# A change to a kernel

A Trainium2 kernel in raw Bass. Each change is traced through the code before it is run; then its result is given, and at the end why.

## The inputs

From the reference program:

~~~python
kernel_name = 'mk_adaln_ffn_d1_seqx_r4_cf9f3c'
_drawn_inputs = setup_inputs
def setup_inputs(seed: int=0):
    np.random.seed(seed)
    _w = jnp.asarray
    def _rec_inputs():
        import jax
        import jax.numpy as jnp
        _rk = jax.random.key(seed)
        x = -0.000125 + 0.9999 * jax.random.normal(jax.random.fold_in(_rk, 1), (128, 64, 256), jnp.float32)
        _lenS = 64 - jax.random.randint(jax.random.fold_in(_rk, 7), (128,), 0, max(1, 64 // 4) + 1, jnp.int32)
        _lenS2 = 64 - jax.random.randint(jax.random.fold_in(_rk, 8), (128,), 0, max(1, 64 // 4) + 1, jnp.int32)
        cond_1024 = 0.00513981 + 1.0024 * jax.random.normal(jax.random.fold_in(_rk, 11), (128, 256), jnp.float32)
        return (x, cond_1024)
    x, cond_1024 = _rec_inputs()
    def _L0_cond_setup():
        import jax, jax.numpy as jnp
        import numpy as np
        IN_FEATURES = 256
        OUT_FEATURES = 256
        BATCH = 32
        SEQ = 256
        EPS = 1e-08
        key = jax.random.key(seed)
        k1, k2, k3 = jax.random.split(key, 3)
        Efou = jax.random.normal(k1, (BATCH, SEQ, IN_FEATURES), dtype=jnp.float32)
        y = jax.random.normal(k2, (BATCH, IN_FEATURES), dtype=jnp.float32)
        weight = jax.random.normal(k3, (IN_FEATURES, OUT_FEATURES), dtype=jnp.float32)
        return {'Efou': Efou, 'y': y, 'weight': weight}
    _L0_cond_all = _L0_cond_setup()
    _L0_cond_in = {k: v for k, v in _L0_cond_all.items() if k in ('weight',)}
    del _L0_cond_all
    def _L0_ffn_setup():
        import jax, jax.numpy as jnp
        import numpy as np
        TOP_K = 2
        CAP_FACTOR = 1.25
        def _gelu(x):
            return 0.5 * x * (1.0 + jnp.tanh(jnp.sqrt(2.0 / jnp.pi) * (x + 0.044715 * x ** 3)))
        key = jax.random.key(seed)
        ks = jax.random.split(key, 6)
        B, S, D, F, E = (4, 512, 256, 1024, 8)
        return {'hidden_states': jax.random.normal(ks[0], (B, S, D), dtype=jnp.float32), 'wr': jax.random.normal(ks[1], (E, D), dtype=jnp.float32) * 0.02, 'w1': jax.random.normal(ks[2], (E, D, F), dtype=jnp.float32) * 0.02, 'b1': jnp.zeros((E, F), dtype=jnp.float32), 'w2': jax.random.normal(ks[3], (E, F, D), dtype=jnp.float32) * 0.02, 'b2': jnp.zeros((E, D), dtype=jnp.float32)}
    _L0_ffn_all = _L0_ffn_setup()
    _L0_ffn_in = {k: v for k, v in _L0_ffn_all.items() if k in ('wr', 'w1', 'b1', 'w2', 'b2')}
    del _L0_ffn_all
    return {'x': x, 'cond_1024': cond_1024, 'L0_cond_weight': _L0_cond_in['weight'], 'L0_ffn_wr': _L0_ffn_in['wr'], 'L0_ffn_w1': _L0_ffn_in['w1'], 'L0_ffn_b1': _L0_ffn_in['b1'], 'L0_ffn_w2': _L0_ffn_in['w2'], 'L0_ffn_b2': _L0_ffn_in['b2']}
def setup_inputs(seed=0):
    import zlib
    import numpy as np
    out = dict(_drawn_inputs(seed))
    spreads = {'L0_ffn_b1': (0.0, 0.305), 'L0_ffn_b2': (0.0, 0.1)}
    factors = {}
    for name, (base, spread) in spreads.items():
        noise = np.random.default_rng([zlib.crc32(name.encode()), seed]).standard_normal(out[name].shape)
        drawn = base * np.exp(spread * noise) if base else spread * noise
        out[name] = jnp.asarray(drawn.astype(out[name].dtype))
    for name, factor in factors.items():
        out[name] = (out[name] * factor).astype(out[name].dtype)
    return out
~~~

## The kernel

This version passes the check below. Parts that the changes do not touch are left out, as marked.

~~~python
from contextlib import ExitStack
import numpy as np
import concourse.bass as bass
from concourse import mybir
F32 = mybir.dt.float32
F32R = mybir.dt.float32r
BF16 = mybir.dt.bfloat16
F16 = mybir.dt.float16
I32 = mybir.dt.int32
ALU = mybir.AluOpType
ACT = mybir.ActivationFunctionType
AX_X = mybir.AxisListType.X
P = 128
B, S, D = 128, 64, 256
E, F, TOP_K = 8, 1024, 2
T = B * S
CAP = max(8, int(max(1, T * TOP_K // E) * 1.25))
KC = D // P
FC = F // P
EPS = 1e-8
TILES = 4
# ... lines 22 to 32 stand in the diff
UPPER_AT = P + E
ROW = 2 * P + E
SUBS = 3
SLOTS = SUBS * P
BLOCKS = -(-CAP // SLOTS)
LEAST = 4
TILES_E = BLOCKS * SUBS
COLS = E * TILES_E
HALF = T // 2
MID = HALF // 2
LAG = 2
MAGIC = float(3 << 22)
RING = 4
H_BANKS = 3
OPEN = 2
assert ROWS == 512 and T % (4 * ROWS) == 0 and BLOCKS < 16 and LEAST * SLOTS <= CAP and COLS <= 256
WCOLS = KC * F
PIECE = 512
PIECES = 2 * WCOLS // PIECE
PAD = SUBS * P
NO_SLOT = float(1 << 16)
BIG = 3.0e38
assert COLS * P < NO_SLOT and MID <= 1 << 11 and SETS % 2 == 0
def build(nc, x, x_t, cond_t, w, wr_t, w1, b1_t, w2, b2, ident, tri, expert_low, slot_base, middle_ids, lanes,
# ... lines 57 to 59 left out
    x_copy = x.rearrange("b s d -> (b s d)").rearrange("(g q r) -> g q r", g=GROUPS, q=16)
# ... lines 61 to 63 left out
    with ExitStack() as ctx:
        def sb(name, shape, dt=F32):
            return ctx.enter_context(nc.sbuf_tensor("sb_" + name, shape, dt))
        def sem(name):
            return ctx.enter_context(nc.semaphore(name))
        bank = [ctx.enter_context(nc.psum_tensor(f"bank{i}", [P, 512], F32)) for i in range(8)]
# ... lines 70 to 77 left out
        lane_sb = sb("lanes", [P, COLS, TILES], F16)
        w_sb = sb("w", [P, KC, D])
        wsq_sb = sb("wsq", [P, KC, D])
        b1_sb = sb("b1", [P, E * FC])
        b2_sb = sb("b2", [P, E * D])
        warm_sb = sb("warm", [P, 1])
        b1_now = [sb(f"b1_now{u}", [P, FC]) for u in range(2)]
        empty_sb = sb("empty", [P, ROW])
        plan_sb = sb("plan_consts", [P, BLOCKS + (E + 1) * E])
        slot_sb = sb("slot_consts", [P, 3, TILES_E])
# ... lines 88 to 91 left out
        plan = sb("plan", [P, 2 * (E + 1)], I32)
        plan_f = sb("plan_f", [P, E + 1])
# ... lines 94 to 100 stand in the diff
        var_t = sb("var_t", [P, KC * B])
        root_t = sb("root_t", [P, KC * B])
        tmp_t = sb("tmp_t", [P, KC * B])
        d_t = sb("d_t", [P, KC, B])
        x_in = [sb(f"x{i}", [P, KC, ROWS]) for i in range(X_RING)]
        hid_t = [sb(f"hid_t{i}", [P, KC, ROWS]) for i in range(2)]
        rows = [sb(f"rows{i}", [P, TS, ROW]) for i in range(ROW_RING)]
# ... lines 108 to 115 stand in the diff
        slot_e = sb("slot_e", RE)
        over = sb("over", RE)
        top = sb("top", [P, 2, TS])
# ... lines 119 to 127 stand in the diff
        lane_of = [sb(f"lane_of{u}", [P, 2, TS], F16) for u in range(2)]
        w_raw = sb("w_raw", [P, 2 * WCOLS])
# ... lines 130 to 136 left out
        XT = KC * SLOTS
# ... lines 138 to 144 left out
        def hot_area(tile, i, n):
            size = TOP_K * n * TILES
            flat = tile[:, :].bitcast(F16)[:, i * size:(i + 1) * size]
            return flat.rearrange("p (c n j) -> p c n j", c=TOP_K, j=TILES)
        lane_hot = [hot_area(h_raw_sb, i, P) for i in range(HOT_RING)]
        col_hot = [hot_area(b2_sb, i, COLS) for i in range(HOT_RING)]
# ... lines 151 to 153 left out
        late_in = sem("late_in")
        b2_in = sem("b2_in")
        set_dve = sem("set_dve")
# ... lines 157 to 165 stand in the diff
        back_done = sem("back_done")
        row_copied = sem("row_copied")
        step = sem("step")
        gap_ready = sem("gap_ready")
        ratio_ready = sem("ratio_ready")
# ... lines 171 to 185 stand in the diff
        cols_ready = sem("cols_ready")
        listed = sem("listed")
# ... lines 188 to 198 left out
        t_done = sem("t_done")
# ... lines 200 to 213 left out
        LATE = 3
# ... lines 215 to 219 left out
        list_half = [list_bank[:, 0:COLS], list_bank[:, 256:256 + COLS]]
        back_bank = [bank[4], bank[5], bank[6]]
        pos_bank = bank[7]
        COUNT_AT = TS * E
        HALF_AT = COUNT_AT + E
# ... lines 225 to 227 left out
        out_filled = 16 * (SUBS + GROUPS)
# ... lines 229 to 232 left out
        def all_blocks(eng, less=0):
            at = less * (E + 1) + E
            return eng.value_load(plan[0:1, at:at + 1], min_val=16 * (E * LEAST - less * LAG)) // 16
        block = ctx.enter_context(nc.Block())
        @block.sync
        def _(sp):
            def load_x(g):
                sp.dma_start(x_in[g % X_RING][:, :, :], x_cols[g, :, :, :]).then_inc(x_loaded[g % X_RING], 16)
            def copy_x(g):
                sp.dma_start(out_copy[g, :, :], x_copy[g, :, :]).then_inc(out_written, 16)
            def load_weights(e):
                sp.dma_start(w_raw[:, 0:WCOLS].rearrange("p (k f) -> p k f", k=KC),
                             w1_rows[e, :, :, :]).then_inc(w_loaded, 16)
                sp.dma_start(w_raw[:, WCOLS:2 * WCOLS].rearrange("p (c d) -> p c d", c=FC),
                             w2_rows[e, :, :, :]).then_inc(w_loaded, 16)
            load_x(0)
# ... lines 249 to 254 stand in the diff
                sp.dma_start(out[T + s * P:T + (s + 1) * P, :], empty_sb[:, 0:D]).then_inc(out_written, 16)
            load_weights(0)
            def store_rows(s):
                sp.wait_ge(rows_ready, s + 1)
                sp.dma_start(hidden[s * TS * P:(s + 1) * TS * P, :].rearrange("(j p) c -> p j c", p=P),
                             rows[s % ROW_RING][:, :, :]).then_inc(rows_stored[s % ROW_RING], 16)
            for g in range(X_RING, GROUPS):
                sp.wait_ge(m_done, KC * (g - X_RING + 1))
                load_x(g)
                if g == X_RING + 2:
# ... lines 265 to 280 stand in the diff
            sp.wait_ge(plan_ready, 1)
            n_all = all_blocks(sp)
            sp.wait_ge(added, n_all * (16 * SUBS))
# ... lines 284 to 331 stand in the diff
                pool.tensor_copy(ids_ring[:, bass.ds((k % 4) * SUBS, SUBS)], block_ids).then_inc(gather_listed, 1)
            def gather():
# ... lines 334 to 338 left out
            def adds(b):
                for s in range(SUBS):
                    pool.wait_ge(y_ready, b * SUBS + (s + 1))
                    pool.sem_inc(pool_paced)
                    if s == 0:
                        pool.tensor_copy(add_ids[:, :], ids_ring[:, bass.ds((b % 4) * SUBS, SUBS)]).then_inc(add_listed, 1)
                        pool.wait_ge(add_listed, b + 1)
                        pool.sem_inc(pool_paced)
                    pool.indirect_dma_start(
                        out, bass.IndirectOffsetOnAxis(add_ids[:, s:s + 1], axis=0),
                        y[s][:, :], None, compute_op=ALU.add,
                    ).then_inc(added, 16)
                pool.wait_ge(added, b * (16 * SUBS) + 16 * SUBS)
                pool.sem_inc(y_free, SUBS)
            def next_block(k, tile):
                pool.wait_ge(t_done, k)
                pool.sem_inc(pool_paced)
                pool.wait_ge(meta_done, k)
                pool.sem_inc(pool_paced)
                list_block(k, tile)
                pool.wait_ge(gather_listed, k + 1)
                pool.sem_inc(pool_paced)
                gather()
            pool.sem_inc(y_free, 1)
# ... lines 363 to 365 left out
            for i in range(ROW_RING):
                pool.wait_ge(rows_stored[i], 16 * (SETS // ROW_RING))
# ... lines 368 to 376 left out
            with pool.Fori(1, E) as e:
                both = pool.value_load(plan[0:1, bass.ds(e + (E + 1), 1)], min_val=0)
                start = both // 16
                with pool.Fori(start, start + both % 16 + LEAST) as b:
                    next_block(b + LAG, e * TILES_E + (b - start) * SUBS)
                    adds(b)
            rest = all_blocks(pool, less=1)
            for i in range(LAG):
                adds(rest + i)
        @block.tensor
        def _(pe):
            pe.wait_ge(set_dve, 4)
            for o in range(KC):
                for k in range(KC):
                    last = pe.matmul(bank[7][:, o * B:(o + 1) * B], wsq_sb[:, k, o * P:(o + 1) * P],
# ... lines 392 to 398 stand in the diff
                        pe.wait_ge(hid_of[(c - M_RING) % KC], (c - M_RING) // KC + 1)
                    for k in range(KC):
                        mm = pe.matmul(m_bank[c % M_RING][:, :], w_sb[:, k, o * P:(o + 1) * P],
                                       x_in[g % X_RING][:, k, :], start=(k == 0), stop=(k == KC - 1))
                    mm.then_inc(m_done, 1)
            def turn_back(g):
                pe.wait_ge(hid_lower, g + 1)
                pe.wait_ge(hid_upper, g + 1)
                for j in range(TILES):
                    t = g * TILES + j
# ... lines 409 to 416 left out
            def positions(s):
                pe.wait_ge(mask_ready, s + 1)
                if s > 0:
                    pe.wait_ge(counted, s)
                if s == SETS // 2:
                    pe.matmul(pos_bank[:, HALF_AT:HALF_AT + E], ones_sb[:, :], before[:, :], start=True, stop=True)
                if s == SETS - 1:
                    for j in range(TS):
                        pe.matmul(pos_bank[:, COUNT_AT:COUNT_AT + E], ones_sb[:, :], mask[:, j, :],
                                  start=(j == 0), stop=False)
                    pe.matmul(pos_bank[:, COUNT_AT:COUNT_AT + E], ones_sb[:, :], before[:, :], start=False, stop=True)
                pe.matmul(pos_bank[:, 0:TS * E], tri_sb[:, :], mask[:, :, :].rearrange("p j e -> p (j e)"),
                          start=True, stop=False)
                for j in range(1, TS):
                    pe.matmul(pos_bank[:, j * E:TS * E], ones_sb[:, :],
                              mask[:, 0:TS - j, :].rearrange("p j e -> p (j e)"), start=False, stop=False)
                pe.matmul(pos_bank[:, 0:TS * E].rearrange("p (j e) -> p j e", e=E), ones_sb[:, :],
                          before[:, :].unsqueeze(1).to_broadcast(RE), start=False, stop=True).then_inc(pos_done, 1)
            def list_slots(g):
                if g == GROUPS // 2:
                    pe.wait_ge(half_saved, 1)
                pe.wait_ge(lanes_numbered, g + 1)
                pe.wait_ge(cols_ready, g + 1)
                for c in range(TOP_K):
                    for j in range(TILES):
                        mm = pe.matmul(list_half[g * 2 // GROUPS], lane_hot[g % HOT_RING][:, c, :, j],
                                       col_hot[g % HOT_RING][:, c, :, j],
                                       start=(g * 2 % GROUPS == 0 and c == 0 and j == 0),
                                       stop=((g + 1) * 2 % GROUPS == 0 and c == TOP_K - 1 and j == TILES - 1))
                mm.then_inc(listed, 1)
            pe.wait_ge(w_in, 16)
            modulate(0)
            for g in range(1, GROUPS):
# ... lines 450 to 464 stand in the diff
                    for s in range(SUBS):
                        mm = pe.transpose(x_bank[k][:, s * P:(s + 1) * P],
                                          xg[:, s, k * UPPER_AT:k * UPPER_AT + P], ident_sb)
                mm.then_inc(t_done, 1)
            def first_product(u, f):
                h = h_bank[f % H_BANKS][:, 0:SLOTS]
                for k in range(KC):
                    cols = slice(k * F + f * P, k * F + (f + 1) * P)
                    rows = slice(k * SLOTS, (k + 1) * SLOTS)
                    pe.matmul(h, w_hi[u][:, cols], xt_hi[:, rows], start=(k == 0), stop=False)
                    pe.matmul(h, w_hi[u][:, cols], xt_lo[:, rows], start=False, stop=False)
                    mm = pe.matmul(h, w_lo[u][:, cols], xt_hi[:, rows], start=False, stop=(k == KC - 1))
                mm.then_inc(h_open, 1)
            def second_product(u, f):
                cols = slice(WCOLS + f * D, WCOLS + (f + 1) * D)
                for s in range(SUBS):
# ... lines 481 to 483 left out
                    pe.matmul(y, hi, w_hi[u][:, cols], start=(f == 0), stop=False)
                    pe.matmul(y, hi, w_lo[u][:, cols], start=False, stop=False)
                    mm = pe.matmul(y, lo, w_hi[u][:, cols], start=False, stop=(f == FC - 1))
# ... lines 487 to 493 left out
            def one_block(u, u_next, b, weights=None):
# ... lines 495 to 507 left out
                if u_next is not None:
                    if weights is not None:
                        pe.wait_ge(w_lo_done, weights)
                    pe.wait_ge(xt_ready, b * KC + 2 * KC)
# ... lines 512 to 523 left out
            pe.wait_ge(xt_ready, KC)
            pe.wait_ge(row_copied, GROUPS * TILES)
# ... lines 526 to 545 left out
        def _(act):
            act.dma_start(ys_t[:, :, :], cond_t.rearrange("(k p) b -> p k b", p=P)).then_inc(cond_in, 16)
            for at in (0, P + 2 * E):
                act.dma_start(back_sb[:, at:at + P], ident).then_inc(const_in, 16)
            act.dma_start(back_sb[:, P:P + 2 * E].rearrange("p (k e) -> p k e", e=E),
                          wr_t.rearrange("(k p) e -> p k e", p=P)).then_inc(const_in, 16)
# ... lines 552 to 557 stand in the diff
                if i == 0:
                    act.wait_ge(w_loaded, n_loaded)
# ... lines 560 to 567 stand in the diff
                    act.wait_ge(back_done, t + 1)
                    act.copy(rows[s % ROW_RING][:, t % TS, 0:2 * P + E],
                             back_bank[t % 3][:, 0:2 * P + E]).then_inc(row_copied, 1)
            def odds(s):
                act.wait_ge(gap_ready, s + 1)
                act.activation(ratio[:, :], gap[:, :], ACT.Exp).then_inc(ratio_ready, 1)
            def scale_hidden(g):
                if g >= 2:
                    act.wait_ge(back_done, TILES * (g - 1))
                act.wait_ge(m_done, KC * g + 1)
                for i in range(GB):
                    cols = slice(i * S, (i + 1) * S)
                    b = g * GB + i
                    ins = act.mul(hid_t[g % 2][:, 0, cols], m_bank[KC * g % M_RING][:, cols], d_t[:, 0, b:b + 1])
                ins.then_inc(hid_lower, 1)
# ... lines 583 to 593 stand in the diff
                act.wait_ge(t_done, b + 1)
                for k in range(KC):
                    act.copy(xt_hi[:, k * SLOTS:(k + 1) * SLOTS], x_bank[k][:, 0:SLOTS]).then_inc(xt_hi_done, 1)
            odds(SETS - 1)
            act.wait_ge(late_in, 16 * LATE)
            act.activation(warm_sb[:, :], empty_sb[:, 0:1], ACT.Gelu_apprx_tanh)
            split_rows(0)
            def gelu(u, b, f):
                act.wait_ge(h_open, b * FC + (f + 1))
                for h in (h_raw[f % RING], h_hi[f % RING][:, :]):
                    ins = act.activation(h, h_bank[f % H_BANKS][:, 0:SLOTS], ACT.Gelu_apprx_tanh,
                                         bias=b1_now[u][:, f:f + 1])
                ins.then_inc(gelu_done, 1)
# ... lines 607 to 636 left out
            one_block(1, E - 1, end - 1, None, last=True)
        @block.vector
# ... lines 639 to 645 stand in the diff
            ys_flat = ys_t[:, :, :].rearrange("p k b -> p (k b)")
            ysq_flat = ysq_t[:, :, :].rearrange("p k b -> p (k b)")
            d_flat = d_t[:, :, :].rearrange("p k b -> p (k b)")
            dve.wait_ge(cond_in, 16)
            dve.tensor_scalar(ys_flat, ys_flat, scale, None, ALU.mult).then_inc(set_dve, 1)
            dve.wait_ge(set_dve, 2)
# ... lines 652 to 657 stand in the diff
            dve.reciprocal(root_t[:, :], root_t[:, :]).then_inc(set_dve, 1)
            dve.wait_ge(set_dve, 6)
            dve.tensor_tensor(tmp_t[:, :], root_t[:, :], root_t[:, :], ALU.mult).then_inc(set_dve, 1)
            dve.wait_ge(set_dve, 7)
            dve.tensor_tensor(tmp_t[:, :], tmp_t[:, :], var_t[:, :], ALU.mult).then_inc(set_dve, 1)
            dve.wait_ge(set_dve, 8)
            dve.tensor_scalar(tmp_t[:, :], tmp_t[:, :], -0.5, 1.5, ALU.mult, ALU.add).then_inc(set_dve, 1)
            dve.wait_ge(set_dve, 9)
            dve.tensor_tensor(d_flat, tmp_t[:, :], root_t[:, :], ALU.mult).then_inc(set_dve, 1)
            dve.wait_ge(const_in, 16 * CONSTS)
            dve.tensor_copy(tri_sb[:, :], tri_f[:, :]).then_inc(set_dve, 1)
            dve.wait_ge(set_dve, 11)
            def split_piece(u, i, count):
                cols = slice(i * PIECE, (i + 1) * PIECE)
                dve.wait_ge(w_hi_done, count)
                dve.tensor_tensor(w_lo[u][:, cols], w_raw[:, cols], w_hi[u][:, cols].bitcast(F32),
                                  ALU.subtract).then_inc(w_lo_done, 1)
            low3 = low_sb[:, :].unsqueeze(1).to_broadcast(RE)
            base3 = base_sb[:, :].unsqueeze(1).to_broadcast(RE)
            def over_e(a):
                return a.unsqueeze(2).to_broadcast(RE)
            def whole(make, *args):
                with nc.allow_low_precision(reason="whole numbers below 2**24"):
                    return make(*args)
            count = [0]
            def mark(ins):
                count[0] += 1
                ins.then_inc(step, 1)
                return count[0]
            def after(n):
                dve.wait_ge(step, n)
            def scale_hidden(g):
                if g >= 2:
                    dve.wait_ge(back_done, TILES * (g - 1))
                c = KC * g + 1
                dve.wait_ge(m_done, c + 1)
                dve.tensor_tensor(hid_t[g % 2][:, 1, :].rearrange("p (b s) -> p b s", s=S),
                                  m_bank[c % M_RING][:, :].rearrange("p (b s) -> p b s", s=S),
# ... lines 696 to 710 stand in the diff
                dve.tensor_tensor(gap[:, :], top[:, 1, :], top[:, 0, :], ALU.subtract).then_inc(gap_ready, 1)
# ... lines 712 to 730 stand in the diff
                n = mark(dve.tensor_tensor(slot_e[:, :, :], pos, base3, ALU.add))
                if s < SETS - 1:
                    after(counts)
# ... lines 734 to 744 stand in the diff
                dve.wait_ge(slots_ready, s + 1)
# ... lines 746 to 758 stand in the diff
                one_hot(hot, P, lane_of, g).then_inc(lanes_ready, 1)
                one_hot(col_hot[g % HOT_RING], COLS, col_of, g).then_inc(cols_ready, 1)
                dve.wait_ge(lanes_ready, g + 1)
# ... lines 762 to 797 stand in the diff
                    dve.wait_ge(xt_hi_done, b * KC + (k + 1))
                    dve.tensor_tensor(xt_lo[:, rows_k], x_bank[k][:, 0:SLOTS], xt_hi[:, rows_k].bitcast(F32),
                                      ALU.subtract).then_inc(xt_ready, 1)
            def take_gates(b, first=False):
                if not first:
                    dve.wait_ge(y_ready, b * SUBS - SUBS)
# ... lines 804 to 813 stand in the diff
                              ALU.is_gt).then_inc(plan_step, 1)
            dve.wait_ge(plan_step, 1)
            dve.tensor_reduce(count_e[:, 0:E], steps_e[:, :, :], AX_X, ALU.add)
            dve.memset(count_e[:, E:E + 1], 0.0).then_inc(plan_step, 1)
            dve.wait_ge(plan_step, 2)
            dve.tensor_scalar(count_e[:, 0:E], count_e[:, 0:E], float(LEAST), None, ALU.max).then_inc(plan_step, 1)
            dve.wait_ge(plan_step, 3)
            dve.tensor_tensor(sums_e[:, :, :], count_e[:, 0:E].unsqueeze(1).to_broadcast([P, E + 1, E]),
                              plan_sb[:, BLOCKS:].rearrange("p (a e) -> p a e", e=E),
                              ALU.mult).then_inc(plan_step, 1)
            dve.wait_ge(plan_step, 4)
            dve.tensor_reduce(before_e[:, :], sums_e[:, :, :], AX_X, ALU.add).then_inc(plan_step, 1)
            dve.tensor_scalar(count_e[:, 0:E], count_e[:, 0:E], -float(LEAST), None, ALU.add).then_inc(plan_step, 1)
            dve.wait_ge(plan_step, 6)
            whole(dve.scalar_tensor_tensor, plan[:, 0:E + 1], before_e[:, :], 16.0, count_e[:, :], ALU.mult, ALU.add)
            dve.scalar_tensor_tensor(plan_f[:, :], before_e[:, :], 16.0, count_e[:, :],
                                     ALU.mult, ALU.add).then_inc(plan_step, 1)
            dve.wait_ge(plan_step, 7)
            whole(dve.tensor_scalar, plan[:, E + 1:], plan_f[:, :], -16.0 * LAG, None, ALU.add).then_inc(plan_ready, 1)
            def split_chunk(b, f):
                dve.wait_ge(gelu_done, b * FC + (f + 1))
# ... lines 835 to 841 stand in the diff
                split_chunk(0, f)
            def one_block(u, e, b, piece0, last=False):
                for f in range(2, FC):
                    split_chunk(b, f)
                    if f == 6 and not last:
                        split_rows(b + 1)
                        take_gates(b + 1, first=isinstance(b, int) and b == 0)
                    if piece0 is not None and f in SPLIT_AT:
                        i = piece0 + SPLIT_AT.index(f)
# ... lines 851 to 856 stand in the diff
                    dve.tensor_tensor(y[s][:, :], y_bank[s][:, 0:D], b2_sb[:, bass.ds(e * D, D)],
                                      ALU.add).then_inc(y_read, 1)
                if not last:
                    split_chunk(b + 1, 1)
                for s in range(SUBS):
                    dve.wait_ge(y_read, b * SUBS + (SUBS + s + 1))
                    dve.tensor_scalar(y[s][:, :], y[s][:, :], gates[:, bass.ds((b % 2) * (SUBS * E) + s * E + e, 1)],
                                      None, ALU.mult).then_inc(y_ready, 1)
# ... lines 865 to 880 left out
def constants():
    p = np.arange(P)
    tile = np.arange(TILES_E)
    more_than = np.arange(BLOCKS) * SLOTS
    earlier = np.arange(E)[None, :] < np.arange(E + 1)[:, None]
    slot_pos = p[:, None] + P * tile[None, :]
# ... lines 887 to 897 left out
def kernel(x, cond_1024, L0_cond_weight, L0_ffn_wr, L0_ffn_w1, L0_ffn_b1, L0_ffn_w2, L0_ffn_b2):
# ... lines 899 to 914 left out
    args = [nc.dram_tensor(k, v.shape, mybir.dt.from_np(v.dtype), kind="ExternalInput").ap()
# ... lines 916 to 920 left out
~~~

## The check

Each version is built for the chip and then run in the instruction-level simulator with its race detector on. The run must end, and the outputs must be finite and agree with the reference within bounds. A version can fail by a data race, a semaphore race, a deadlock, NaN or inf, wrong values, a read of memory that it has not written, or a refusal by the build. The simulator fills memory that was never written with NaN and refuses most reads of bytes that still belong to an earlier tile.

## Change 1, to the kernel above

~~~diff
--- before.py
+++ after.py
@@ -22,11 +22,11 @@
 ROWS = TILES * P
 GROUPS = T // ROWS
 GB = ROWS // S
-PAIR = 2
-SETS = GROUPS // PAIR
-TS = PAIR * TILES
+JOINED = 4
+SETS = GROUPS // JOINED
+TS = JOINED * TILES
 X_RING = 4
-ROW_RING = 4
+ROW_RING = 2
 HOT_RING = 3
 M_RING = 3
 GATE_AT = P
@@ -94,7 +94,6 @@
         valid = sb("valid", [P, E, TILES_E])
         upper = sb("upper", [P, E, TILES_E])
         lower_list = sb("lower_list", [P, COLS])
-        base_ids = sb("base_ids", [P, E, TILES_E])
         ids = sb("ids", [P, COLS], I32)
         ys_t = sb("ys_t", [P, KC, B])
         ysq_t = sb("ysq_t", [P, KC, B])
@@ -108,8 +107,8 @@
         RE = [P, TS, E]
         rest = sb("rest", RE)
         hit = sb("hit", RE)
-        first = [sb(f"first{u}", RE) for u in range(2)]
-        second = [sb(f"second{u}", RE) for u in range(2)]
+        chosen = sb("chosen", [P, 2, TS, E])
+        first, second = chosen[:, 0, :, :], chosen[:, 1, :, :]
         mask = sb("mask", RE, BF16)
         of_set = sb("of_set", [P, E], BF16)
         before = sb("before", [P, E], BF16)
@@ -119,9 +118,8 @@
         low = sb("low", [P, 2, TS])
         gap = sb("gap", [P, TS])
         ratio = sb("ratio", [P, TS])
-        gate = [sb(f"gate{u}", [P, 2, TS]) for u in range(2)]
+        gate = sb("gate", [P, 2, TS])
         picked = sb("picked", [P, 2, TS, E])
-        weighed = sb("weighed", [P, 2, TS, E])
         slot_of = sb("slot_of", [P, 2, TS])
         near = sb("near", [P, 2, TS])
         col_of = [sb(f"col_of{u}", [P, 2, TS], F16) for u in range(2)]
@@ -157,9 +155,11 @@
         pad_zero = sem("pad_zero")
         set_pe = sem("set_pe")
         set_act = sem("set_act")
+        zeros = sem("zeros")
         w_loaded = sem("w_loaded")
         x_loaded = [sem(f"x_loaded{i}") for i in range(X_RING)]
-        xs_ready = sem("xs_ready")
+        xs_lower = sem("xs_lower")
+        xs_upper = sem("xs_upper")
         m_done = sem("m_done")
         hid_lower = sem("hid_lower")
         hid_upper = sem("hid_upper")
@@ -171,15 +171,11 @@
         mask_ready = sem("mask_ready")
         counted = sem("counted")
         pos_done = sem("pos_done")
-        gates_ready = sem("gates_ready")
-        gates_weighed = sem("gates_weighed")
         rows_ready = sem("rows_ready")
         lanes_found = sem("lanes_found")
         lanes_numbered = sem("lanes_numbered")
-        halves_known = sem("halves_known")
         half_saved = sem("half_saved")
         base_step = sem("base_step")
-        base_ready = sem("base_ready")
         rows_stored = [sem(f"rows_stored{i}") for i in range(ROW_RING)]
         slots_ready = sem("slots_ready")
         lanes_ready = sem("lanes_ready")
@@ -249,6 +245,7 @@
             sp.dma_start(w_sb[:, :, :], w.rearrange("(k p) o -> p k o", p=P)).then_inc(w_in, 16)
             for g in range(1, X_RING):
                 load_x(g)
+            sp.wait_ge(zeros, 1)
             sp.wait_ge(set_dve, 1)
             for s in range(SUBS):
                 sp.dma_start(hidden[T + s * P:T + (s + 1) * P, :], empty_sb[:, :]).then_inc(pad_zero, 16)
@@ -265,16 +262,17 @@
                     for tile, src in ((plan_sb[:, :], plan_consts), (b1_sb[:, :], b1_t),
                                       (slot_sb[:, :, :], slot_consts.rearrange("p (v t) -> p v t", v=3))):
                         sp.dma_start(tile, src).then_inc(late_in, 16)
-                if g % 2 == 0 and g >= 8:
-                    store_rows((g - 8) // 2)
-            for s in range(GROUPS // 2 - 4, SETS):
-                store_rows(s)
+                copy_x(g - X_RING)
+                if g % JOINED == 2 and g >= 2 * JOINED:
+                    store_rows(g // JOINED - 2)
+            store_rows(SETS - 2)
+            for g in range(GROUPS - X_RING, GROUPS):
+                copy_x(g)
+            store_rows(SETS - 1)
+            sp.wait_ge(t_done, 1)
+            sp.dma_start(b2_sb[:, :], b2.rearrange("e d -> (e d)").partition_broadcast(P)).then_inc(b2_in, 16)
             sp.wait_ge(w_lo_done, PIECES)
             load_weights(1)
-            sp.wait_ge(listed, GROUPS)
-            sp.dma_start(b2_sb[:, :], b2.rearrange("e d -> (e d)").partition_broadcast(P)).then_inc(b2_in, 16)
-            for g in range(GROUPS):
-                copy_x(g)
             with sp.Fori(0, E - 2) as e:
                 sp.wait_ge(w_lo_done, PIECES * (e + 2))
                 load_weights(e + 2)
@@ -284,48 +282,6 @@
             sp.sem_inc(sp_paced)
         @block.gpsimd
         def _(pool):
-            def scale_x(g):
-                pool.wait_ge(x_loaded[g % X_RING], 16 * (g // X_RING + 1))
-                for k in range(KC):
-                    cols = x_in[g % X_RING][:, k, :].rearrange("p (b s) -> p b s", s=S)
-                    pool.tensor_tensor(cols, cols, ys_t[:, k, g * GB:(g + 1) * GB].unsqueeze(2).to_broadcast([P, GB, S]),
-                                       ALU.mult).then_inc(xs_ready, 1)
-            def weigh_gates(s):
-                pool.wait_ge(gates_ready, s + 1)
-                if s > 0:
-                    pool.wait_ge(rows_ready, s)
-                pool.tensor_tensor(weighed[:, 0, :, :], first[s % 2][:, :, :],
-                                   gate[s % 2][:, 0, :].unsqueeze(2).to_broadcast(RE), ALU.mult)
-                pool.tensor_tensor(weighed[:, 1, :, :], second[s % 2][:, :, :],
-                                   gate[s % 2][:, 1, :].unsqueeze(2).to_broadcast(RE), ALU.mult).then_inc(gates_weighed, 1)
-                pool.wait_ge(gates_weighed, s + 1)
-                pool.tensor_tensor(rows[s % ROW_RING][:, :, GATE_AT:GATE_AT + E], weighed[:, 0, :, :],
-                                   weighed[:, 1, :, :], ALU.add).then_inc(rows_ready, 1)
-            pool.wait_ge(set_dve, 2)
-            scale_x(0)
-            scale_x(1)
-            for g in range(GROUPS):
-                if g + 2 < GROUPS:
-                    scale_x(g + 2)
-                if g % 2 == 0 and g >= 2:
-                    weigh_gates(g // 2 - 1)
-            weigh_gates(SETS - 1)
-            EC = [P, E, TILES_E]
-            def over_experts(v):
-                return slot_sb[:, v, :].unsqueeze(1).to_broadcast(EC)
-            pool.wait_ge(late_in, 16 * LATE)
-            pool.wait_ge(halves_known, 2)
-            pool.tensor_scalar(upper[:, :, :], upper[:, :, :], float(HALF), None, ALU.mult).then_inc(base_step, 1)
-            pool.wait_ge(base_step, 1)
-            pool.tensor_tensor(upper[:, :, :], upper[:, :, :], over_experts(2), ALU.add).then_inc(base_step, 1)
-            pool.wait_ge(base_step, 2)
-            pool.tensor_tensor(upper[:, :, :], upper[:, :, :], valid[:, :, :], ALU.mult).then_inc(base_step, 1)
-            pool.wait_ge(base_step, 3)
-            pool.tensor_tensor(base_ids[:, :, :], upper[:, :, :], over_experts(1), ALU.add).then_inc(base_step, 1)
-            pool.wait_ge(base_step, 4)
-            pool.wait_ge(half_saved, 1)
-            pool.tensor_tensor(base_ids[:, :, :], base_ids[:, :, :], lower_list[:, :].rearrange("p (e t) -> p e t", e=E),
-                               ALU.add).then_inc(base_ready, 1)
             def list_block(k, tile):
                 block_ids = ids[:, bass.ds(tile, SUBS)]
                 pool.tensor_copy(gather_ids[:, :], block_ids)
@@ -392,7 +348,8 @@
                                      ysq_t[:, k, :], start=(k == 0), stop=(k == KC - 1))
             last.then_inc(set_pe, 1)
             def modulate(g):
-                pe.wait_ge(xs_ready, KC * (g + 1))
+                pe.wait_ge(xs_lower, g + 1)
+                pe.wait_ge(xs_upper, g + 1)
                 for o in range(KC):
                     c = KC * g + o
                     if c >= M_RING:
@@ -450,15 +407,20 @@
                 modulate(g)
                 if g == 1:
                     pe.wait_ge(const_in, 16 * CONSTS)
-                if g >= 3 and g % 2 == 1:
-                    positions((g - 3) // 2)
+                if g % JOINED == 1 and g > JOINED:
+                    positions(g // JOINED - 1)
                 turn_back(g - 1)
-                if g >= 4:
-                    list_slots(g - 4)
+                if g % JOINED == 3 and g > JOINED:
+                    list_slots(g - 7)
+                    list_slots(g - 6)
+                if g % JOINED == 0 and g > JOINED:
+                    list_slots(g - 6)
+                    list_slots(g - 5)
             turn_back(GROUPS - 1)
-            list_slots(GROUPS - 4)
+            list_slots(GROUPS - 6)
+            list_slots(GROUPS - 5)
             positions(SETS - 1)
-            for g in range(GROUPS - 3, GROUPS):
+            for g in range(GROUPS - JOINED, GROUPS):
                 list_slots(g)
             def transpose_block():
                 for k in range(KC):
@@ -552,6 +514,18 @@
             for tile, src in ((tri_f, tri), (low_sb, expert_low), (base_sb, slot_base), (ids_sb, middle_ids)):
                 act.dma_start(tile[:, :], src).then_inc(const_in, 16)
             act.dma_start(lane_sb[:, :, :], lanes.rearrange("p (n j) -> p n j", j=TILES)).then_inc(const_in, 16)
+            act.wait_ge(zeros, 1)
+            act.activation(warm_sb[:, :], empty_sb[:, 0:1], ACT.Sqrt)
+            def scale_x(g):
+                act.wait_ge(x_loaded[g % X_RING], 16 * (g // X_RING + 1))
+                for i in range(GB):
+                    cols = x_in[g % X_RING][:, 0, i * S:(i + 1) * S]
+                    b = g * GB + i
+                    ins = act.mul(cols, cols, ys_t[:, 0, b:b + 1])
+                ins.then_inc(xs_lower, 1)
+            act.wait_ge(set_dve, 2)
+            scale_x(0)
+            scale_x(1)
             act.wait_ge(set_dve, 5)
             act.activation(root_t[:, :], var_t[:, :], ACT.Sqrt).then_inc(set_act, 1)
             def split_piece(u, i, n_loaded):
@@ -560,8 +534,8 @@
                 cols = slice(i * PIECE, (i + 1) * PIECE)
                 act.copy(w_hi[u][:, cols], w_raw[:, cols]).then_inc(w_hi_done, 1)
             def copy_back(g):
-                s = g // PAIR
-                if g % PAIR == 0 and s >= ROW_RING:
+                s = g // JOINED
+                if g % JOINED == 0 and s >= ROW_RING:
                     act.wait_ge(rows_stored[s % ROW_RING], 16 * (s // ROW_RING))
                 for j in range(TILES):
                     t = g * TILES + j
@@ -583,11 +557,13 @@
             act.wait_ge(set_dve, 10)
             scale_hidden(0)
             for g in range(GROUPS):
+                if g + 2 < GROUPS:
+                    scale_x(g + 2)
                 if g + 1 < GROUPS:
                     scale_hidden(g + 1)
+                if g % JOINED == 0 and g > 0:
+                    odds(g // JOINED - 1)
                 copy_back(g)
-                if g % 2 == 0 and g >= 2:
-                    odds(g // 2 - 1)
                 if 2 <= g < 2 + PIECES:
                     split_piece(0, g - 2, 32)
             def split_rows(b):
@@ -639,7 +615,8 @@
         def _(dve):
             def by_batch(tile, k, g):
                 return tile[:, k, g * GB:(g + 1) * GB].unsqueeze(2).to_broadcast([P, GB, S])
-            dve.memset(empty_sb[:, :], 0.0).then_inc(set_dve, 1)
+            dve.memset(empty_sb[:, 0:1], 0.0).then_inc(zeros, 1)
+            dve.memset(empty_sb[:, 1:], 0.0).then_inc(set_dve, 1)
             dve.memset(ones_sb[:, :], 1.0)
             dve.memset(before[:, :], 0.0)
             scale = 1.0 / float(np.sqrt(np.float32(D)))
@@ -652,6 +629,12 @@
             dve.tensor_tensor(ysq_flat, ys_flat, ys_flat, ALU.mult).then_inc(set_dve, 1)
             dve.wait_ge(w_in, 16)
             dve.tensor_tensor(wsq_sb[:, :, :], w_sb[:, :, :], w_sb[:, :, :], ALU.mult).then_inc(set_dve, 1)
+            def scale_x(g):
+                dve.wait_ge(x_loaded[g % X_RING], 16 * (g // X_RING + 1))
+                cols = x_in[g % X_RING][:, 1, :].rearrange("p (b s) -> p b s", s=S)
+                dve.tensor_tensor(cols, cols, by_batch(ys_t, 1, g), ALU.mult).then_inc(xs_upper, 1)
+            scale_x(0)
+            scale_x(1)
             dve.wait_ge(set_pe, 1)
             dve.tensor_scalar(var_t[:, :], bank[7][:, 0:KC * B], EPS, None, ALU.add).then_inc(set_dve, 1)
             dve.wait_ge(set_act, 1)
@@ -696,15 +679,13 @@
                                   by_batch(d_t, 1, g), ALU.mult).then_inc(hid_upper, 1)
             def choose(s):
                 dve.wait_ge(row_copied, TS * (s + 1))
-                if s >= 2:
-                    dve.wait_ge(rows_ready, s - 1)
                 logits = rows[s % ROW_RING][:, :, GATE_AT:GATE_AT + E]
                 after(mark(dve.tensor_reduce(top[:, 0, :], logits, AX_X, ALU.max)))
                 after(mark(dve.tensor_tensor(hit[:, :, :], logits, over_e(top[:, 0, :]), ALU.is_equal)))
                 after(mark(dve.tensor_tensor(hit[:, :, :], hit[:, :, :], low3, ALU.mult)))
                 after(mark(dve.tensor_reduce(low[:, 0, :], hit[:, :, :], AX_X, ALU.min)))
-                after(mark(dve.tensor_tensor(first[s % 2][:, :, :], low3, over_e(low[:, 0, :]), ALU.is_equal)))
-                after(mark(dve.scalar_tensor_tensor(rest[:, :, :], first[s % 2][:, :, :], -BIG, logits,
+                after(mark(dve.tensor_tensor(first, low3, over_e(low[:, 0, :]), ALU.is_equal)))
+                after(mark(dve.scalar_tensor_tensor(rest[:, :, :], first, -BIG, logits,
                                                     ALU.mult, ALU.add)))
                 after(mark(dve.tensor_reduce(top[:, 1, :], rest[:, :, :], AX_X, ALU.max)))
                 n = mark(dve.tensor_tensor(hit[:, :, :], rest[:, :, :], over_e(top[:, 1, :]), ALU.is_equal))
@@ -712,19 +693,22 @@
                 after(n)
                 after(mark(dve.tensor_tensor(hit[:, :, :], hit[:, :, :], low3, ALU.mult)))
                 after(mark(dve.tensor_reduce(low[:, 1, :], hit[:, :, :], AX_X, ALU.min)))
-                after(mark(dve.tensor_tensor(second[s % 2][:, :, :], low3, over_e(low[:, 1, :]), ALU.is_equal)))
-                dve.tensor_tensor(mask[:, :, :], first[s % 2][:, :, :], second[s % 2][:, :, :], ALU.add).then_inc(mask_ready, 1)
+                after(mark(dve.tensor_tensor(second, low3, over_e(low[:, 1, :]), ALU.is_equal)))
+                dve.tensor_tensor(mask[:, :, :], first, second, ALU.add).then_inc(mask_ready, 1)
             def set_gates(s):
                 dve.wait_ge(ratio_ready, s + 1)
-                m = mark(dve.tensor_scalar(gate[s % 2][:, 1, :], ratio[:, :], 1.0, None, ALU.add))
+                after(mark(dve.tensor_scalar(gate[:, 1, :], ratio[:, :], 1.0, None, ALU.add)))
+                after(mark(dve.reciprocal(gate[:, 0, :], gate[:, 1, :])))
+                after(mark(dve.tensor_tensor(gate[:, 1, :], gate[:, 0, :], ratio[:, :], ALU.mult)))
+                after(mark(dve.tensor_tensor(picked[:, :, :, :], chosen[:, :, :, :],
+                                             gate[:, :, :].unsqueeze(3).to_broadcast([P, 2, TS, E]), ALU.mult)))
+                after(mark(dve.tensor_tensor(rows[s % ROW_RING][:, :, GATE_AT:GATE_AT + E], picked[:, 0, :, :],
+                                             picked[:, 1, :, :], ALU.add)))
+                dve.sem_inc(rows_ready, 1)
+            def find_slots(s):
                 counts = None
                 if s < SETS - 1:
                     counts = mark(whole(dve.tensor_reduce, of_set[:, :], mask[:, :, :].rearrange("p j e -> p e j"), AX_X, ALU.add))
-                after(m)
-                after(mark(dve.reciprocal(gate[s % 2][:, 0, :], gate[s % 2][:, 1, :])))
-                dve.tensor_tensor(gate[s % 2][:, 1, :], gate[s % 2][:, 0, :], ratio[:, :], ALU.mult).then_inc(gates_ready, 1)
-                return counts
-            def find_slots(s, counts):
                 dve.wait_ge(pos_done, s + 1)
                 pos = pos_bank[:, 0:TS * E].rearrange("p (j e) -> p j e", e=E)
                 dve.tensor_scalar(over[:, :, :], pos, float(CAP), NO_SLOT, ALU.is_gt, ALU.mult)
@@ -734,11 +718,11 @@
                     dve.tensor_tensor(before[:, :], before[:, :], of_set[:, :], ALU.add).then_inc(counted, 1)
                 after(n)
                 after(mark(dve.tensor_tensor(slot_e[:, :, :], slot_e[:, :, :], over[:, :, :], ALU.add)))
-                dve.tensor_tensor(picked[:, 0, :, :], first[s % 2][:, :, :], slot_e[:, :, :], ALU.mult)
-                after(mark(dve.tensor_tensor(picked[:, 1, :, :], second[s % 2][:, :, :], slot_e[:, :, :], ALU.mult)))
+                after(mark(dve.tensor_tensor(picked[:, :, :, :], chosen[:, :, :, :],
+                                             slot_e[:, :, :].unsqueeze(1).to_broadcast([P, 2, TS, E]), ALU.mult)))
                 after(mark(dve.tensor_reduce(slot_of[:, :, :], picked[:, :, :, :], AX_X, ALU.add)))
                 if s >= 2:
-                    dve.wait_ge(cols_ready, PAIR * (s - 1))
+                    dve.wait_ge(cols_ready, JOINED * (s - 1))
                 after(mark(dve.tensor_scalar(near[:, :, :], slot_of[:, :, :], 1.0 / P, 0.5 / P - 0.5, ALU.mult, ALU.add)))
                 dve.tensor_scalar(col_of[s % 2][:, :, :], near[:, :, :], MAGIC, -MAGIC,
                                   ALU.add, ALU.add).then_inc(slots_ready, 1)
@@ -746,13 +730,13 @@
                 dve.scalar_tensor_tensor(lane_of[s % 2][:, :, :], col_of[s % 2][:, :, :], -float(P),
                                          slot_of[:, :, :], ALU.mult, ALU.add).then_inc(lanes_found, 1)
             def one_hot(hot, n, of, g):
-                at = g % PAIR * TILES
+                at = g % JOINED * TILES
                 shape = [P, TOP_K, n, TILES]
                 return dve.tensor_tensor(hot, lane_sb[:, 0:n, :].unsqueeze(1).to_broadcast(shape),
-                                         of[g // PAIR % 2][:, :, at:at + TILES].unsqueeze(2).to_broadcast(shape),
+                                         of[g // JOINED % 2][:, :, at:at + TILES].unsqueeze(2).to_broadcast(shape),
                                          ALU.is_equal)
             def list_group(g):
-                dve.wait_ge(lanes_found, g // PAIR + 1)
+                dve.wait_ge(lanes_found, g // JOINED + 1)
                 if g >= HOT_RING:
                     dve.wait_ge(listed, g - HOT_RING + 1)
                 hot = lane_hot[g % HOT_RING]
@@ -762,36 +746,51 @@
                 numbers = ids_sb[:, g * TILES:(g + 1) * TILES].unsqueeze(1).unsqueeze(1)
                 dve.tensor_tensor(hot, hot, numbers.to_broadcast([P, TOP_K, P, TILES]),
                                   ALU.mult).then_inc(lanes_numbered, 1)
-            counts = None
+            EC = [P, E, TILES_E]
+            def over_experts(v):
+                return slot_sb[:, v, :].unsqueeze(1).to_broadcast(EC)
+            def save_half():
+                dve.wait_ge(late_in, 16 * LATE)
+                dve.wait_ge(listed, GROUPS // 2)
+                dve.tensor_tensor(lower_list[:, :].rearrange("p (e t) -> p e t", e=E),
+                                  list_half[0].rearrange("p (e t) -> p e t", e=E), over_experts(1),
+                                  ALU.add).then_inc(half_saved, 1)
             for g in range(GROUPS):
                 scale_hidden(g)
-                if g == GROUPS // 2 + 4:
-                    dve.wait_ge(listed, GROUPS // 2)
-                    dve.tensor_copy(lower_list[:, :], list_half[0]).then_inc(half_saved, 1)
-                if g % 2 == 0:
-                    if g >= 4:
-                        list_group(g - 3)
-                    if g >= 2:
-                        choose(g // 2 - 1)
-                        counts = set_gates(g // 2 - 1)
-                elif g >= 3:
-                    find_slots((g - 3) // 2, counts)
-                    list_group(g - 3)
+                if g + 2 < GROUPS:
+                    scale_x(g + 2)
                 if 3 <= g < 3 + PIECES:
                     split_piece(0, g - 3, g - 2)
+                if g == GROUPS // 2 + 5:
+                    save_half()
+                if g % JOINED == 0 and g > 0:
+                    choose(g // JOINED - 1)
+                if g % JOINED == 1 and g > JOINED:
+                    find_slots(g // JOINED - 1)
+                    set_gates(g // JOINED - 1)
+                if g % JOINED == 2 and g > JOINED:
+                    list_group(g - 6)
+                    list_group(g - 5)
+                if g % JOINED == 3 and g > JOINED:
+                    list_group(g - 5)
+                    list_group(g - 4)
             choose(SETS - 1)
             set_gates(SETS - 1)
-            list_group(GROUPS - 3)
-            find_slots(SETS - 1, None)
+            find_slots(SETS - 1)
+            for g in range(GROUPS - JOINED, GROUPS):
+                list_group(g)
             totals = pos_bank[:, COUNT_AT:COUNT_AT + E]
-            EC = [P, E, TILES_E]
-            slot_pos = slot_sb[:, 0, :].unsqueeze(1).to_broadcast(EC)
-            dve.wait_ge(late_in, 16 * LATE)
-            dve.tensor_tensor(valid[:, :, :], totals.unsqueeze(2).to_broadcast(EC), slot_pos, ALU.is_gt).then_inc(halves_known, 1)
-            dve.tensor_tensor(upper[:, :, :], pos_bank[:, HALF_AT:HALF_AT + E].unsqueeze(2).to_broadcast(EC), slot_pos,
-                              ALU.is_le).then_inc(halves_known, 1)
-            list_group(GROUPS - 2)
-            list_group(GROUPS - 1)
+            dve.tensor_tensor(valid[:, :, :], totals.unsqueeze(2).to_broadcast(EC), over_experts(0), ALU.is_gt)
+            dve.tensor_tensor(upper[:, :, :], pos_bank[:, HALF_AT:HALF_AT + E].unsqueeze(2).to_broadcast(EC),
+                              over_experts(0), ALU.is_le).then_inc(base_step, 1)
+            dve.wait_ge(base_step, 1)
+            dve.scalar_tensor_tensor(upper[:, :, :], upper[:, :, :], float(HALF), over_experts(2), ALU.mult,
+                                     ALU.add).then_inc(base_step, 1)
+            dve.wait_ge(base_step, 2)
+            dve.tensor_tensor(upper[:, :, :], upper[:, :, :], valid[:, :, :], ALU.mult).then_inc(base_step, 1)
+            dve.wait_ge(base_step, 3)
+            dve.tensor_tensor(upper[:, :, :], upper[:, :, :], lower_list[:, :].rearrange("p (e t) -> p e t", e=E),
+                              ALU.add).then_inc(base_step, 1)
             def split_rows(b):
                 for k in range(KC):
                     rows_k = slice(k * SLOTS, (k + 1) * SLOTS)
@@ -804,10 +803,9 @@
                 dve.wait_ge(gathered, b * (16 * SUBS) + 16 * SUBS)
                 into = gates[:, bass.ds((b % 2) * (SUBS * E), SUBS * E)].rearrange("p (s e) -> p s e", e=E)
                 dve.tensor_copy(into, xg[:, :, GATE_AT:GATE_AT + E]).then_inc(meta_done, 1)
-            dve.wait_ge(late_in, 16 * LATE)
-            dve.wait_ge(base_ready, 1)
+            dve.wait_ge(base_step, 4)
             dve.wait_ge(listed, GROUPS)
-            whole(dve.tensor_tensor, ids[:, :], list_half[1], base_ids[:, :, :].rearrange("p e t -> p (e t)"),
+            whole(dve.tensor_tensor, ids[:, :], list_half[1], upper[:, :, :].rearrange("p e t -> p (e t)"),
                   ALU.add).then_inc(ids_ready, 1)
             dve.tensor_tensor(steps_e[:, :, :], totals.unsqueeze(2).to_broadcast([P, E, BLOCKS]),
                               plan_sb[:, 0:BLOCKS].unsqueeze(1).to_broadcast([P, E, BLOCKS]),
@@ -835,7 +833,6 @@
                 dve.tensor_tensor(h_lo[f % RING][:, :], h_raw[f % RING],
                                   h_hi[f % RING][:, :].bitcast(F32), ALU.subtract).then_inc(h_ready, 1)
             dve.sem_inc(y_read, SUBS)
-            dve.wait_ge(b2_in, 16)
             split_rows(0)
             take_gates(0, first=True)
             for f in range(2):
@@ -851,6 +848,8 @@
                         split_piece(1 - u, i, PIECES * (e + 1) + (i + 1))
                 if not last:
                     split_chunk(b + 1, 0)
+                if isinstance(b, int) and b == 0:
+                    dve.wait_ge(b2_in, 16)
                 for s in range(SUBS):
                     dve.wait_ge(y_free, b * SUBS + 1)
                     dve.wait_ge(y_done, b * SUBS + (s + 1))
~~~

### Trace

1. The diff in its order.
   - Constants: PAIR 2 becomes JOINED 4; with GROUPS = 16, SETS = 4 and TS = 16. ROW_RING goes from 4 to 2.
   - Buffers: `base_ids` and `weighed` go; `first`/`second` become halves of `chosen`; `gate` is single.
   - Semaphores: `zeros`, `xs_lower`, `xs_upper` are new; `xs_ready`, `gates_ready`, `gates_weighed`, `halves_known`, `base_ready` go.
   - SP: extra wait on `zeros`; `copy_x` and `store_rows` rescheduled; `b2_sb` loads after `t_done` 1.
   - Pool: input scaling, gate weighing and base ids removed.
   - PE: two waits in `modulate`; new schedule for `positions` and `list_slots`.
   - ACT: warm Sqrt, `scale_x` on half 0, `odds` before `copy_back`.
   - DVE: split memset, `scale_x` on half 1, gates, slots, `save_half`, base ids, later `b2_in` wait.

2. Start-up. `set_dve` counts: memset 1, ys 2, ysq 3, wsq 4, var 5, reciprocal 6, tmp 7 to 9, d 10, tri 11. The first memset now feeds `zeros`, the second `set_dve`, so later counts stand. SP waits for both before reading all of `empty_sb`. ACT reads only column 0, after `zeros`. `scale_x` on ACT waits for `set_dve` 2, and DVE has already waited for 2 itself. No value is read unwritten.

3. Is x fully scaled before the matmul? ACT writes `x_in[..][:, 0, ...]` in eight muls, incrementing on the last; the Trainium skill's PSUM page says the ScalarE queue is strict FIFO. DVE writes `[:, 1, :]`. PE waits for `xs_lower` and `xs_upper` at g + 1. The ring slot is reloaded only after `m_done` KC*(g-3), which follows both. The eight muls cover 8 × 64 = 512 columns. Closed by PE's two waits.

4. Does ROW_RING = 2 deadlock? `copy_back(8)` (s=2) waits for `rows_stored[0]` ≥ 16. SP issues `store_rows(0)` at g=10, after `m_done` 14 (groups 0 to 6) and `rows_ready` 1, which DVE gives at g=5. `copy_back(12)` waits for `rows_stored[1]` ≥ 16: SP issues `store_rows(1)` at g=14, after `m_done` 22, so `modulate(10)`, which PE reaches before `turn_back(9)`. `rows_ready` 2 needs `set_gates(1)` at DVE g=9, which needs `odds(1)` at ACT g=8, placed before `copy_back(8)`. No edge leads back. At the end each ring entry has two stores, matching Pool's 16 * (4 // 2) = 32.

5. Set 0 by hand. DVE g=4: `choose(0)` waits for `row_copied` 16, copies of groups 0 to 3; PE's `turn_back(3)` at g=4 needs `hid_upper` 4, from DVE g=3. The preceding `split_piece(0, 1, 2)` needs ACT's piece 1, issued at ACT g=3. `gap_ready` frees ACT's `odds(0)` at g=4; before it ACT does `scale_hidden(5)`, waiting for `m_done` 11 (c=10), which needs `hid_upper` 4. PE g=5 runs `modulate(5)`, whose c=11 needs `hid_lower` 5, given at ACT g=3, then `positions(0)`. DVE g=5 gets `pos_done` 1. This chain progresses.

6. List ordering. PE: g=7 lists 0,1; g=8: 2,3; g=11: 4,5; g=12: 6,7; g=15: 8,9; tail 10,11, positions(3), 12 to 15. DVE makes 0,1 at g=6; 2,3 at g=7; 4,5 at g=10; 6,7 at g=11; 8,9 at g=14; 10,11 at g=15; 12 to 15 at the end. Every group appears once. With HOT_RING = 3, group 3 waits for `listed` 1: PE g=7's `turn_back(6)` needs `hid_upper` 7, from DVE g=6. Group 7 needs `listed` 5 (PE g=11), group 11 needs 9 (PE g=15), whose `turn_back(14)` needs `hid_upper` 15 from DVE g=14. None waits on itself.

7. Is the half list saved in time? `save_half` at DVE g=13 waits for `listed` 8, given at PE g=12. PE's `list_slots(8)` at g=15 waits for `half_saved`, so the new start flag and the DVE read of that bank never meet. `late_in` 48 is issued at SP g=6, so `slot_sb` is there. The guard holds both ways.

8. Positions with TS=16. Columns 0 to 127, counts at 128, half at 136 to 143: inside 512. The half count at s=2 sums sets 0 and 1, which is 4096 rows = HALF. Later start flags clear bits, not data, per the Trainium skill's PSUM page; the count group closes before the next start. `counted` still separates DVE's reads of the bank from the next set's matmuls.

9. Single `chosen`, `gate` and `picked`: can a later set overwrite them early? `find_slots` and `set_gates` run on DVE at g=5, each picked step under `after(mark(...))`; `choose(1)` comes at g=8. The mask is read by PE before `pos_done`, which DVE has awaited. The count reduction reads `mask` after `scale_hidden`, `scale_x` and, through g=10, `split_piece`, with waits in between. `gate` writes precede the broadcast product, each waited. The gate write over `rows[...][GATE_AT]` follows all logits reads, and `rows_ready` is raised after the `after`. Broadcast shapes [P,2,16,8] have three free dimensions, as the existing one-hot operands do.

10. `col_of` reuse: set 2 writes entry 0 at g=13, after `cols_ready` 4; set 3 waits for 8, both already given. The one-hots read lanes before `lanes_ready`. Nothing stale is used.

11. Base ids: (upper*HALF + slot2)*valid + (lower half + slot1), then list_half[1] is added. The removed Pool chain formed the same sum. `base_step` counts 1 to 4 match the waits; `valid` finishes in order before the second step. `lower_list` was written long before, and `half_saved` reaches DVE back through PE and `listed`. Reads of totals follow `pos_done` 4.

12. `b2_sb` holds `col_hot` (3 × 1344 F16 = 8064 of 8192 bytes). Could the load overwrite live one-hots? Block 0's transposes follow all `list_slots` on PE, and the tensor-engine page of the Trainium skill says matmuls complete in program order, so `t_done` 1 implies those reads ended. DVE's `b2_in` wait precedes the first bias add if block 0 comes with b as the integer 0; the call is left out, but `take_gates(b + 1, first=isinstance(b, int) and b == 0)` relies on that too. `t_done` 1 needs only gathers, after SP's `store_rows(3)`, already issued.

13. Space: set-wide scratch grows by about 2 KiB, offset by roughly 1.2 KiB removed. `rows` stays 33792 bytes. `copy_x` covers 0 to 11 in the loop and 12 to 15 after: 16 copies, same `out_written` total.

14. Weighing: no fault survives. The riskiest new access is the DMA into `b2_sb` over the one-hot area, closed by `sp.wait_ge(t_done, 1)`; next is the two-deep row ring, closed by `rows_stored`. Left-out uses of removed names are the remaining doubt. The forecast is a pass.

Verdict before the run: it passes the check (chance of passing: 88 in 100).

### Result

The version failed with a data race.

~~~text
RaceCondition: Single-core race (core 0)
READ(sb_mask) without proper synchronization with prior op WRITE(sb_mask) which is DVE instruction #143, but this READ is only synchronized with DVE instructions through #142.
Prior Instruction I-4048 : DVE TensorTensor wait:S[step]>=55 out=[dt.bfloat16@sb_mask_set:[[128, 128], [1, 128]]] in=[dt.float32@sb_chosen_set:[[256, 128], [1, 128]], dt.float32@sb_chosen_set+128:[[256, 128], [1, 128]]] op=AluOpType.add  update:S[mask_ready]++1
Current Instruction I-4057 : DVE TensorReduce out=[dt.bfloat16@sb_of_set_set:[[8, 128], [1, 8]]] in=[dt.bfloat16@sb_mask_set:[[128, 128], [1, 8], [8, 16]]] op=AluOpType.add axis=AxisListType.X  update:S[step]++1
~~~

## Trying a fix

The message sets DVE's write of `mask` (#143) against the `of_set` reduction, covered only through #142. A set raises `step` 22 times and `choose` 11, so `step` 55 is set 2: mask written at g=12, reduced at g=13. Step 9 counts on intervening waits, but at g=13 `m_done` 28, `x_loaded` and `listed` 8 all come from work before `positions(2)`, PE's wait for that mask. At g=5 and g=9 `split_piece` waits for an ACT copy behind a `turn_back` that follows `positions`. The change moved `odds` before `copy_back`, so `ratio_ready` lost that order, and moved the reduction into `find_slots` ahead of `pos_done`. A repair must order the mask write before the reduction; `pos_done` s + 1, already awaited there, follows PE's wait on `mask_ready` s + 1.

~~~diff
--- before.py
+++ after.py
@@ -707,8 +707,8 @@
                 dve.sem_inc(rows_ready, 1)
             def find_slots(s):
+                dve.wait_ge(pos_done, s + 1)
                 counts = None
                 if s < SETS - 1:
                     counts = mark(whole(dve.tensor_reduce, of_set[:, :], mask[:, :, :].rearrange("p j e -> p e j"), AX_X, ALU.add))
-                dve.wait_ge(pos_done, s + 1)
                 pos = pos_bank[:, 0:TS * E].rearrange("p (j e) -> p j e", e=E)
                 dve.tensor_scalar(over[:, :, :], pos, float(CAP), NO_SLOT, ALU.is_gt, ALU.mult)
~~~

With the wait ahead of the reduction, every set's mask write reaches DVE back through `mask_ready`, PE and `pos_done`. No count changes. No deadlock arises: `positions(s)` needs only `mask_ready` s + 1 and `counted` s, both given before this call. The remaining risk is a second race that this one hid, most likely in the end phase or in the load of `b2_sb`; the printed orders there appear closed. Chance of passing: 84 in 100.

The patched version passed the check.

The run confirms that the race is gone and that no other fault shows in the simulator; the patched version was not run on a chip. The patch cures the fault but orders slightly more than needed: the reduction needs only a wait for its own set's `mask_ready`, and now also waits for PE's position matmuls. No other printed place needs the same mend.

## Why change 1 failed

The rule that decides the case is the checker's: even a same-engine read needs synchronization with the write, through a wait that implies it or an explicit drain. Before the change, `set_gates` waited for `ratio_ready` ahead of the reduction. ACT raised it in `odds`, after a `copy_back` whose `turn_back` stood behind `positions(s)` on PE.

On a chip, `scale_hidden(13)`, `scale_x(15)` and `save_half` lie between. The VectorE page measured that one intervening DVE op removes stale reads, so harm is unlikely (not run). There the page is milder than the message, though it also says that AWS's compiler wants a semaphore.

The trace in hindsight. Step 9 went wrong: "The count reduction reads `mask` after `scale_hidden`, `scale_x` and, through g=10, `split_piece`, with waits in between." It noticed that `split_piece` ends, yet never asked which wait implies `mask_ready` at g=13. Its sentence "The mask is read by PE before `pos_done`, which DVE has awaited" is true of the next set's overwrite of `mask`, but it did not cover this read: in the failing version the `pos_done` wait stood after the reduction. The patched version moves it ahead.

Step 1 listed the move of `odds` before `copy_back`, and step 5 used the new order only to test progress. Neither asked what `ratio_ready` had ordered until then. No step recorded that the reduction had also left `set_gates`, and so no longer stood behind `ratio_ready` at all. Step 14's "no fault survives" rested on these gaps and is false. Tracing set 2 as well as set 0 would have shown the gap.

To carry over. When a change reorders work across engines or moves a same-engine read out from behind a wait, derive for every loop trip which wait implies the producer's semaphore, especially after a conditional instruction such as `split_piece` stops. Intervening instructions on the same engine did not satisfy this checker.
